# A change to a kernel

A Trainium2 kernel in raw Bass. Each change is traced through the code before it is run; then its result is given, and at the end why.

## The inputs

From the reference program:

~~~python
kernel_name = 'mk_vit_tower_cls_d1_tok_img256_r4_778c12'
~~~

The reference program's inputs, by name, type and shape:

~~~text
x: float32 [32, 1, 224, 224]
cls_tok: float32 [1, 1, 64]
L0_tok_W: float32 [64, 49]
L0_tok_b: float32 [64]
L0_tok_pos: float32 [1, 1024, 64]
L0_attn_dt: float32 [64, 16]
L0_attn_B_w: float32 [16, 64]
L0_attn_C_w: float32 [64, 16]
L0_attn_conv_w: float32 [64, 1, 4]
L0_attn_conv_b: float32 [64]
L0_attn_in_w: float32 [128, 64]
L0_attn_in_b: float32 [128]
L0_attn_out_w: float32 [64, 64]
L0_attn_out_b: float32 [64]
L0_attn_gamma: float32 [64]
L0_attn_beta: float32 [64]
L0_ffn_ln1_w: float32 [64]
L0_ffn_ln2_w: float32 [64]
L0_ffn_wq: float32 [64, 64]
L0_ffn_wk: float32 [32, 64]
L0_ffn_wv: float32 [32, 64]
L0_ffn_wo: float32 [64, 64]
L0_ffn_router_w: float32 [8, 64]
L0_ffn_w1: float32 [8, 170, 64]
L0_ffn_w2: float32 [8, 64, 170]
L0_ffn_w3: float32 [8, 170, 64]
~~~

## The kernel

This version passes the check below. Parts that the changes do not touch are left out, as marked.

~~~python
from contextlib import ExitStack
import concourse.bass as bass
from concourse import mybir
F32 = mybir.dt.float32
BF16 = mybir.dt.bfloat16
F16 = mybir.dt.float16
ALU = mybir.AluOpType
ACT = mybir.ActivationFunctionType
AX_X = mybir.AxisListType.X
P = 128
D = 64
IMG, PATCH = 224, 7
# ... lines 13 to 20 left out
NH, NKV, HD = 4, 2, 16
QK = (NH + NKV) * HD
TILES = 8
# ... lines 24 to 30 left out
    kind, e = UNITS[i]
    return e if kind == "e" else NE + e
def unit_rows(i):
    kind, e = UNITS[i]
# ... lines 35 to 40 left out
START = 8
# ... lines 42 to 58 left out
def shape_constants():
    import numpy as np
    c = np.zeros((P, C_END), np.float32)
# ... lines 62 to 101 left out
def lay_out(a):
    import numpy as np
    def both(w):
        n, m = w.shape
        out = np.zeros((2 * n, 2 * m), np.float32)
# ... lines 107 to 114 left out
    early = (np.zeros((P, EARLY_END), np.float32), EARLY)
    late = (np.zeros((P, LATE_END), np.float32), LATE)
    vec = np.zeros((P, 32), np.float32)
# ... lines 118 to 152 left out
    for name in ("w1", "w3"):
        w, raw = a["L0_ffn_" + name], np.zeros((P, SLOTS * P), np.float32)
# ... lines 155 to 169 left out
        def sb(name, cols, dt=F32):
            return ctx.enter_context(nc.sbuf_tensor(name, [P, cols], dt))
# ... lines 172 to 198 left out
        self.psum = ctx.enter_context(nc.psum_tensor("psum", [P, 8, 512], F32))
        self.bank = [self.psum[:, i, :] for i in range(8)]
# ... lines 201 to 214 left out
def mix_order(pairs):
    order = []
    for s in range(-2, pairs + QUAD + 1):
# ... lines 218 to 220 left out
        step = [("embed", s + 2), ("mean", s + 1), ("scale", s)]
        step += {0: [("decay", g)], 2: [("c", p + 2), ("out", p), ("out", p + 1), ("gated", p + 2), ("gated", p + 3),
                     ("take_out", p), ("take_out", p + 1)],
                 3: [("out", p + 2), ("out", p + 3), ("take_out", p + 2), ("take_out", p + 3)]}.get(back, [])
        step += [("res", s), ("xp", s), ("var", s + 1)]
        step += [("states", g)] if back == 1 else []
        step.append(("conv", s - 1))
        step += {0: [("scan", g)], 1: [("c", p), ("gated", p), ("gated", p + 1)]}.get(back, [])
        by_group = ("decay", "scan", "states")
        order += [(kind, x) for kind, x in step if 0 <= x < (pairs // QUAD if kind in by_group else pairs)]
        order += [("first", n) for n in FIRST_AT.get(s, ())]
    return order
FIRST_PRODUCTS = (1, 4, 8, 10, 15, 17, 20, 22)
def mix_slots(pairs):
    products = []
    for kind, x in mix_order(pairs):
        if kind in ("embed", "mean", "res", "xp", "var", "decay", "out"):
# ... lines 238 to 245 left out
    earlier = {key: products[u - 4] if u >= 4 else None for u, key in enumerate(products)}
    return slot, earlier
def mix(nc, chip, dram, images):
    pairs = images // 2
    h_dram, o_dram = dram["h"], dram["mixed"]
    order = mix_order(pairs)
    slot, earlier = mix_slots(pairs)
    with ExitStack() as ctx:
        def sem(name):
            return ctx.enter_context(nc.semaphore(name))
# ... lines 256 to 271 left out
        names = """embed_ready h_ready mean_ready xc_ready sq_ready var_ready log_ready rstd_ready u_ready
            res_ready gate_ready xp_summed xp_ready conv_steps xconv_ready dt_ready decay_ready b_ready
            scan_ready bx_ready states_ready carried_ready y_ready c_ready g_ready out_ready o_ready
            stats_ready""".split()
# ... lines 276 to 285 left out
        def _(sp):
# ... lines 287 to 296 left out
            for kind, p in order:
# ... lines 298 to 326 left out
        def _(act):
            act.wait_ge(early_loaded, 16)
            for kind, x in order:
# ... lines 330 to 374 left out
        def _(dve):
# ... lines 376 to 379 left out
            for kind, x in order:
# ... lines 381 to 387 left out
                elif kind == "mean":
# ... lines 389 to 391 left out
                    dve.tensor_tensor(halves(xc[x % H_RING][:, :]), halves(h[x % H_RING][:, 1:T]),
                                      product(("mean", x)), ALU.subtract).then_inc(s["xc_ready"], 1)
# ... lines 394 to 420 left out
                elif kind == "states":
# ... lines 422 to 424 left out
                    dve.tensor_tensor(states[:, 1:], states[:, 1:], scan[:, :], ALU.subtract).then_inc(s["y_ready"], 1)
# ... lines 426 to 445 left out
                elif kind == "first" and x in (2, 7, 12, 13, 14, 18, 19, 21, 23, 24, 25, 26):
                    dve.wait_ge(first, x - 1)
                    if x == 2:
                        ins = dve.tensor_tensor(f_xc, chip.pos[:, 0:1], one_column(1), ALU.subtract)
# ... lines 450 to 467 left out
        def _(pe):
# ... lines 469 to 471 left out
            def slot_free(key):
                if earlier[key] is not None:
                    kind, x = earlier[key]
# ... lines 475 to 493 left out
            for kind, x in order:
# ... lines 495 to 548 left out
def normalize(nc, chip, dram, images):
    turns = images // 4
    with ExitStack() as ctx:
        counts = []
        def sem(name):
            counts.append(ctx.enter_context(nc.semaphore(name)))
            return counts[-1]
# ... lines 556 to 561 left out
        own, both, spread, var = small("own", 2), small("both", 1), small("spread", 1), small("var", 1)
# ... lines 563 to 572 left out
        rows_loaded, cleared, prepared, peaks = sem("rows_loaded"), sem("n_cleared"), sem("prepared"), sem("peaks")
        names = """scaled_ready h_ready mean_ready xc_ready sq_ready var_ready log_ready rstd_ready
            log2_ready norms_ready z_ready hn_ready""".split()
        s = {name: sem("n_" + name) for name in names}
        bank = chip.bank
# ... lines 578 to 582 left out
        def _(sp):
# ... lines 584 to 586 left out
            def store(i):
# ... lines 588 to 604 left out
            for i in range(turns - 1):
# ... lines 606 to 608 left out
                store(i)
            store(turns - 1)
# ... lines 611 to 613 left out
        def _(pool):
            pool.memset(ones[:, :], 1.0).then_inc(cleared, 1)
        @block.tensor
        def _(pe):
# ... lines 618 to 627 left out
            for i in range(turns):
# ... lines 629 to 636 left out
                if i == 2:
                    pe.wait_ge(prepared, START + 13)
                    pe.transpose(bank[7][0:2, 0:P], largest[:, :], chip.const(C_IDENT)).then_inc(peaks, 1)
                    pe.wait_ge(cleared, START + 1)
# ... lines 641 to 676 left out
        def _(dve):
            def prepare(i):
# ... lines 679 to 684 left out
                elif i in (1, 2):
# ... lines 686 to 691 left out
                    dve.tensor_reduce(largest[:, k:k + 1], w[:, :], AX_X, ALU.max)
                    dve.tensor_reduce(smallest[:, k:k + 1], w[:, :], AX_X, ALU.min).then_inc(prepared, 1)
                    if k == 1:
# ... lines 695 to 698 left out
                        dve.tensor_reduce(peak[0:2, :], bank[7][0:2, 0:P], AX_X, ALU.max).then_inc(prepared, 1)
# ... lines 700 to 711 left out
                elif i in (4, 5):
# ... lines 713 to 717 left out
                    dve.scalar_tensor_tensor(to[:, half:], rows_of[k][:, :], by, to[:, 0:half], ALU.mult, ALU.subtract)\
# ... lines 719 to 723 left out
            dve.tensor_tensor(spread[:, :], own[:, 0:1], both[:, :], ALU.subtract).then_inc(batch, 1)
# ... lines 725 to 734 left out
            dve.tensor_tensor(chip.v("bn_b"), chip.v("beta"), both[:, :], ALU.subtract).then_inc(batch, 1)
            for i in range(turns):
# ... lines 737 to 741 left out
                for k in range(2):
                    dve.wait_ge(s["mean_ready"], START + n[k])
                    dve.tensor_tensor(thirds(xc[k][:, :]), thirds(h[k][:, :]), chip.thirds(3 * k), ALU.subtract)\
# ... lines 745 to 753 left out
HI, MID, LO = range(3)
Q_TERMS = (HI, HI, MID, HI, LO, MID)
K_TERMS = (HI, MID, HI, LO, HI, MID)
TERMS = len(Q_TERMS)
SPLIT = TERMS * HD
BIASED = SPLIT + 3
M_COLS = TILES * NH + 1
# ... lines 761 to 771 left out
    return [(c, j, max(lo, P * j), hi - max(lo, P * j))
            for c, (lo, hi) in enumerate(Q_CHUNKS) for j in range(9) if P * j < hi]
MAX_ITEMS = max_items()
SETS = prob_sets()
N_MAX, N_SETS = len(MAX_ITEMS), len(SETS)
DIAGONAL_SETS = [t for t, (c, j, _, _) in enumerate(SETS) if P * j >= Q_CHUNKS[c][0] and j < TILES]
def diagonal_alone(q):
    tile, _, heads, first, n, _ = MAX_ITEMS[q]
    return tile < TILES and heads == 1 and first + n == P * (tile + 1)
LAST_SET = [max(t for t, x in enumerate(SETS) if x[0] == c) for c in range(3)]
RING = 8
def value_groups():
    groups, first = [], 0
    for last in LAST_SET:
        while first <= last:
            alone = first == last
            groups.append([first] if alone else [first, first + 1])
            first = groups[-1][-1] + 1
    return groups
VALUE_GROUPS = value_groups()
def attention_tasks(images):
    tasks = {}
    def task(engine, key, cost, order, *after, lands=0.0):
        tasks[key] = (engine, cost, order, [x for x in after if x is not None], lands)
    def back(kind, m, x, per, n):
        at = m * per + x - n
        return (kind, *divmod(at, per)) if at >= 0 else None
    def earlier(kind, m, n, x=0):
        return (kind, m - n, x) if m >= n else None
# ... lines 801 to 808 stand in the diff
                 earlier("split", m, 1, 1) if c == 0 else None)
# ... lines 810 to 828 stand in the diff
        for t in range(N_SETS):
            c, j, _, n = SETS[t]
            masked = 2 if P * j >= Q_CHUNKS[c][0] and j < TILES else 0
            for half in range(2):
                x = 2 * t + half
                task("pe", ("score", m, x), 0.02 + 2 * max(n * 0.00042, 0.06) , m + x / (2 * N_SETS),
                     ("place", m, 0) if x == 0 else None, back("exp", m, x, 2 * N_SETS, 2),
                     back("score", m, x, 2 * N_SETS, 1))
                ring = m * N_SETS + t - RING // 2
                freed = ("values", ring // N_SETS, group_of[ring % N_SETS]) if ring >= 0 else None
                task("act", ("exp", m, x), 0.15 + 2 * n * 0.00078, m + x / (2 * N_SETS), ("score", m, x), freed,
                     back("exp", m, x, 2 * N_SETS, 1))
                if masked:
                    task("pool", ("clear", m, x), 0.5, m + x / (2 * N_SETS) - 0.5, ("exp", m, x))
        for g, sets in enumerate(VALUE_GROUPS):
            c = SETS[sets[0]][0]
            first_of_chunk = SETS[sets[0]][1] == 0
            cost = 0.17 + sum(max(SETS[t][3] * 0.00181, 0.12) for t in sets)
            task("pe", ("values", m, g), cost, m + (sets[-1] + 2.5) / N_SETS, ("exp", m, 2 * sets[-1] + 1),
                 *[("clear", m, 2 * t + half) for t in sets if t in DIAGONAL_SETS for half in range(2)],
                 ("take_v", m, 0), back("gather", m, c, 3, 1) if first_of_chunk else None,
                 back("values", m, g, n_groups, 1))
        for c in range(3):
            w = Q_CHUNKS[c][1] - Q_CHUNKS[c][0]
            at = m + (LAST_SET[c] + 2.5) / N_SETS
            task("act", ("gather", m, c), 0.1 + w * 0.00083, at - 0.2, ("values", m, group_of[LAST_SET[c]]),
                 back("norm", m, c, 3, 1))
            task("dve", ("norm", m, c), 0.4 + w * 0.0042, at, ("gather", m, c), back("output", m, c, 3, 1))
# ... lines 857 to 863 stand in the diff
    tasks = attention_tasks(images)
    waiting = {key: len(x[3]) for key, x in tasks.items()}
    users = {}
    for key, x in tasks.items():
        for a in x[3]:
            users.setdefault(a, []).append(key)
    ready = {e: [] for e in ("pe", "dve", "act", "pool", "sp")}
    usable = {key: 0.0 for key in tasks}
    free = {e: 0.0 for e in ready}
    plan = {e: [] for e in ready}
    shared_reader, shared_free = None, 0.0
    for key, n in waiting.items():
        if n == 0:
            ready[tasks[key][0]].append(key)
    left = len(tasks)
    while left:
        best = None
        for e, keys in ready.items():
            for key in keys:
                start = max(free[e], usable[key])
                if key[0] in SHARED_READERS:
                    if shared_reader is not None:
                        continue
                    start = max(start, shared_free)
                rank = (start, tasks[key][2])
                if best is None or rank < best[0]:
                    best = (rank, e, key)
        (start, _), e, key = best
        _, cost, _, _, lands = tasks[key]
# ... lines 893 to 895 left out
        end = start + cost + (0.25 if e == "pe" else 0.15) + lands
# ... lines 897 to 902 left out
            waiting[user] -= 1
            if waiting[user] == 0:
                ready[tasks[user][0]].append(user)
        left -= 1
    return plan
def attend(nc, chip, dram, images):
    bank, psum = chip.bank, chip.psum
    dram["parts"] = nc.dram_tensor("scratch_parts", [2, QK, 3, TP], BF16, kind="Internal").ap()
    dram["shift"] = nc.dram_tensor("scratch_shift", [2, 3 * M_COLS, P], BF16, kind="Internal").ap()
    plan = attention_plan(images)
    shared_uses = [x for x in plan["pe"] if x[0] in SHARED_READERS]
    use_of = {x: n + 1 for n, x in enumerate(shared_uses)}
    with ExitStack() as ctx:
        counts = []
        def sem(name):
            counts.append(ctx.enter_context(nc.semaphore("a_" + name)))
            return counts[-1]
        def sb(name, cols, dt=F32):
            return ctx.enter_context(nc.sbuf_tensor("a_" + name, [P, cols], dt))
        hn = [sb(f"hn{k}", TP) for k in range(2)]
        z = [sb(f"z{k}", TP) for k in range(2)]
        by_cos, by_sin, qk = sb("by_cos", TP), sb("by_sin", TP), sb("qk", TP)
        rest = sb("rest", TP)
        parts = sb("parts", 3 * TP, BF16)
        flat = [sb(f"split{k}", (NH + NKV) * TP, BF16) for k in range(3)]
        split = [x[:, :].rearrange("p (h n) -> p h n", h=NH + NKV) for x in flat]
        values = [sb(f"values{k}", 9 * NKV * 32) for k in range(2)]
        v = [x[:, :].rearrange("p (t g c) -> p t g c", t=9, g=NKV) for x in values]
        probs = [sb(f"probs{r}", 2 * 384) for r in range(RING)]
# ... lines 932 to 947 stand in the diff
        shared_ready, shared_read = sem("shared_ready"), sem("shared_read")
        split_steps = sem("split_steps")
        parts_stored = sem("parts_stored")
        split_loaded = [sem(f"split_loaded{k}") for k in range(3)]
        shift_stored = sem("shift_stored")
        shift_placed = [sem(f"shift_placed{k}") for k in range(3)]
        max_scores, max_taken = sem("max_scores"), sem("max_taken")
        shift_steps = sem("shift_steps")
        scores, exps, summed_sets = sem("scores"), sem("exps"), sem("summed_sets")
        cut = sem("cut")
        unnormed_ready = sem("unnormed_ready")
        turned, inverted, scaled = sem("turned"), sem("inverted"), sem("scaled")
        y_ready = sem("y_ready")
        x2_stored = sem("x2_stored")
        NSPLIT, NSHIFT, SHIFT_DMAS, SPLIT_DMAS, N_CLEARED = 5, 5, 2 * 16, 2 * TERMS * 16, 14
        start_counts(nc, counts)
        block = ctx.enter_context(nc.Block())
        @block.sync
        def _(sp):
            def load_hn(m):
                if m > 1:
                    sp.wait_ge(shared_ready, START + max(use_of["project", m - 2, 0], use_of["turn", m - 2, 5]))
                sp.dma_start(hn[m % 2][0:D, :], bass.AP(dram["hn"].tensor, m * D * TP, [[TP, D], [1, TP]]))\
                  .then_inc(hn_loaded[m % 2], 16)
            def load_z(m):
                if m > 1:
                    sp.wait_ge(shared_read, START + use_of["output", m - 2, 2])
                sp.dma_start(z[m % 2][0:D, :], bass.AP(dram["z"].tensor, m * D * TP, [[TP, D], [1, TP]]))\
                  .then_inc(z_loaded[m % 2], 16)
            def lay_out(m):
                if m > 2:
                    sp.wait_ge(scores, START + (m - 2) * 2 * N_SETS)
                if m > 1:
                    sp.wait_ge(split_loaded[(m - 2) % 3], START + ((m - 2) // 3 + 1) * SPLIT_DMAS)
                sp.wait_ge(split_steps, START + (m + 1) * NSPLIT)
                at, tensor = m % 2 * (QK * 3 * TP), dram["parts"].tensor
                sp.dma_start(bass.AP(tensor, at, [[3 * TP, QK], [1, 3 * TP]]), parts[0:QK, :]).then_inc(parts_stored, 16)
                sp.wait_ge(parts_stored, START + 16 * (m + 1))
                for t in range(TERMS):
                    rows = slice(HD * t, HD * (t + 1))
                    for first, n, term in ((0, NH, Q_TERMS[t]), (NH, NKV, K_TERMS[t])):
                        src = bass.AP(tensor, at + first * HD * 3 * TP + term * TP,
                                      [[3 * TP, HD], [HD * 3 * TP, n], [1, TP]])
                        sp.dma_start(split[m % 3][rows, first:first + n, :], src).then_inc(split_loaded[m % 3], 16)
            def place_shift(m):
                sp.wait_ge(shared_read, START + use_of["shift_rows", m, 0])
                at, tensor = m % 2 * (3 * M_COLS * P), dram["shift"].tensor
                sp.dma_start(bass.AP(tensor, at, [[P, 3 * M_COLS], [1, P]]), shift_row[0:3 * M_COLS, :])\
                  .then_inc(shift_stored, 16)
                sp.wait_ge(shift_stored, START + 16 * (m + 1))
                rows = slice(SPLIT, BIASED)
                sp.dma_start(split[m % 3][rows, 0:NH, 0:L], bass.AP(tensor, at, [[M_COLS * P, 3], [L, NH], [1, L]]))\
                  .then_inc(shift_placed[m % 3], 16)
                sp.dma_start(split[m % 3][rows, 0:NH, L:TP],
                             bass.AP(tensor, at + NH * L + 30, [[M_COLS * P, 3], [32, NH], [1, 2]]))\
                  .then_inc(shift_placed[m % 3], 16)
            def store_x2(m):
                sp.wait_ge(shared_read, START + use_of["output", m, 2])
                sp.dma_start(bass.AP(dram["x2"].tensor, m * D * TP, [[TP, D], [1, TP]]), x2[0:D, :])\
                  .then_inc(x2_stored, 16)
                sp.dma_start(bass.AP(dram["x2"].tensor, (images + m % 2) * D * TP + m // 2, [[TP, D], [1, 1]]),
                             x2[0:D, L:T], allow_slow_non_contiguous=True).then_inc(x2_stored, 16)
            sp.wait_ge(cleared, START + N_CLEARED)
            for kind, m, _ in plan["sp"]:
                if kind == "load_hn":
                    load_hn(m)
                elif kind == "load_z":
                    load_z(m)
                elif kind == "layout":
                    lay_out(m)
                elif kind == "place":
                    place_shift(m)
                elif kind == "store":
                    store_x2(m)
            sp.wait_ge(x2_stored, START + 32 * images)
        @block.gpsimd
        def _(pool):
            for k in range(2):
                pool.memset(values[k][:, 0:TILES * NKV * 32], 1.0).then_inc(cleared, 1)
                pool.memset(values[k][:, TILES * NKV * 32:], 0.0).then_inc(cleared, 1)
            pool.memset(maxima[:, :], -3e38).then_inc(cleared, 1)
            pool.wait_ge(cleared, START + N_CLEARED - 2)
            for k in range(2):
                pool.memset(values[k][0:1, TILES * NKV * 32:], 1.0).then_inc(cleared, 1)
            pool.wait_ge(cleared, START + N_CLEARED)
            p3 = parts[0:QK, :].rearrange("p (a n) -> p a n", a=3)
            def clear_later(m, x):
                t, half = divmod(x, 2)
                pool.wait_ge(exps, START + 2 * m * N_SETS + x + 1)
                block_of = pr[(2 * m * N_SETS + x) % RING][:, :, 0:P]
                pool.affine_select(block_of, block_of, [[0, 2], [1, P]], ALU.is_ge, nothing, 0, -1).then_inc(cut, 1)
            nothing = pool.to_reg(0.0)
            for kind, m, x in plan["pool"]:
                if kind == "clear":
                    clear_later(m, x)
                elif x == 0:
                    pool.wait_ge(shared_read, START + use_of["turn", m, 5])
                    pool.tensor_tensor(qk[0:QK, :], by_cos[0:QK, :], by_sin[0:QK, :], ALU.add).then_inc(split_steps, 1)
                elif x == 1:
                    pool.wait_ge(parts_stored, START + 16 * m)
                    pool.tensor_tensor(p3[:, HI, :], by_cos[0:QK, :], by_sin[0:QK, :], ALU.add).then_inc(split_steps, 1)
                elif x == 2:
                    pool.wait_ge(split_steps, START + m * NSPLIT + 2)
                    pool.tensor_tensor(rest[0:QK, :], qk[0:QK, :], p3[:, HI, :], ALU.subtract).then_inc(split_steps, 1)
                elif x == 3:
                    pool.tensor_tensor(p3[:, MID, :], qk[0:QK, :], p3[:, HI, :], ALU.subtract).then_inc(split_steps, 1)
                else:
                    pool.wait_ge(split_steps, START + m * NSPLIT + 4)
                    pool.tensor_tensor(p3[:, LO, :], rest[0:QK, :], p3[:, MID, :], ALU.subtract).then_inc(split_steps, 1)
        @block.scalar
        def _(act):
            act.wait_ge(cleared, START + N_CLEARED)
            def exponentials(m, x):
                t, half = divmod(x, 2)
                _, j, _, n = SETS[t]
                keys, at = P if j < TILES else 1, m * N_SETS + t
                if at >= RING // 2:
                    act.wait_ge(summed_sets, START + at - RING // 2 + 1)
                act.wait_ge(scores, START + 2 * m * N_SETS + x + 1)
                b = SCORE_BANKS[half]
                act.activation(pr[(2 * at + half) % RING][0:keys, :, 0:n], psum[0:keys, b:b + 2, 0:n], ACT.Exp,
                               scale=HD ** -0.5).then_inc(exps, 1)
            def take_v(m):
                act.wait_ge(shared_ready, START + use_of["project", m, 0])
                if m > 1:
                    act.wait_ge(summed_sets, START + (m - 1) * N_SETS)
                got = shared[:, 0:9 * NKV * HD].rearrange("p (t g c) -> p t g c", t=9, g=NKV)
# ... lines 1075 to 1077 left out
            def take_row(m):
                if m > 0:
                    act.wait_ge(shift_placed[(m - 1) % 3], START + ((m - 1) // 3 + 1) * SHIFT_DMAS)
                act.wait_ge(shared_ready, START + use_of["shift_rows", m, 0])
                act.activation(shift_row[0:3 * M_COLS, :], shared[:, :].bitcast(BF16)[0:3 * M_COLS, 0:P], ACT.Copy)\
                   .then_inc(shared_read, 1)
            def gather(m, c):
                w = Q_CHUNKS[c][1] - Q_CHUNKS[c][0]
                act.wait_ge(summed_sets, START + m * N_SETS + LAST_SET[c] + 1)
                act.wait_ge(turned, START + 3 * m + c)
                act.activation(unnormed[:, 0:w], summed[:, 0:w], ACT.Copy).then_inc(unnormed_ready, 1)
            for kind, m, x in plan["act"]:
                if kind == "exp":
                    exponentials(m, x)
                elif kind == "take_v":
                    take_v(m)
                elif kind == "take_row":
                    take_row(m)
                elif kind == "gather":
                    gather(m, x)
        @block.vector
        def _(dve):
            for k in range(2):
                dve.memset(hn[k][D:P, :], 0.0).then_inc(cleared, 1)
            for k in range(3):
                dve.memset(flat[k][SPLIT:P, NH * TP:], 1.0).then_inc(cleared, 1)
            dve.memset(causal[:, 0:512 - P], 0.0).then_inc(cleared, 1)
            dve.tensor_copy(causal[:, 512 - P:512], chip.const(C_MASK_Q)).then_inc(cleared, 1)
            dve.wait_ge(cleared, START + N_CLEARED)
            def take_turn(m, c):
                third, swapped = divmod(c, 2)
                to, table = (by_sin, C_SIN) if swapped else (by_cos, C_COS)
                cols = slice(third * THIRD, (third + 1) * THIRD)
                if c == 0 and m > 0:
                    dve.wait_ge(split_steps, START + (m - 1) * NSPLIT + 2)
                dve.wait_ge(shared_ready, START + use_of["turn", m, c])
                dve.tensor_tensor(to[0:QK, cols], shared[0:QK, 0:THIRD], chip.const(table, TP)[0:QK, cols], ALU.mult)\
                   .then_inc(shared_read, 1)
            def take_max(m, q):
                tile, h, heads, _, n, part = MAX_ITEMS[q]
                at = m * N_MAX + q
                got = bank[MAX_BANKS[at % 2]]
                dve.wait_ge(max_scores, START + at + 1)
                col = h * TILES + tile
                if diagonal_alone(q):
                    dve.tensor_tensor_reduce(allowed[at % 2][:, 0:n], got[:, 0:n], causal[:, 512 - n:512], 1.0, -3e38,
                                             ALU.add, ALU.max, mx[:, part, col:col + 1]).then_inc(max_taken, 1)
                elif tile < TILES:
                    dve.tensor_reduce(mx[:, part, col:col + (heads - 1) * TILES + 1:TILES],
                                      got[:, 0:heads * n].rearrange("p (h n) -> p h n", h=heads), AX_X, ALU.max)\
                       .then_inc(max_taken, 1)
                else:
                    dve.tensor_reduce(mx[:, part, M_COLS - 1:M_COLS], got[:, 0:n], AX_X, ALU.max).then_inc(max_taken, 1)
            def split_shift(m):
                step = m * NSHIFT
                dve.wait_ge(max_taken, START + (m + 1) * N_MAX)
                if m > 0:
                    dve.wait_ge(shared_ready, START + use_of["shift_rows", m - 1, 0])
                dve.tensor_reduce(shift[:, :], mx.rearrange("p a m -> p m a"), AX_X, ALU.max).then_inc(shift_steps, 1)
                dve.wait_ge(shift_steps, START + step + 1)
                dve.tensor_scalar(sp3[:, HI, :], shift[:, :], -1.0, None, ALU.mult).then_inc(shift_steps, 1)
                dve.wait_ge(shift_steps, START + step + 2)
                dve.scalar_tensor_tensor(shift_rest[:, :], shift[:, :], -1.0, sp3[:, HI, :], ALU.mult, ALU.subtract)\
                   .then_inc(shift_steps, 1)
                dve.wait_ge(shift_steps, START + step + 3)
                dve.tensor_copy(sp3[:, MID, :], shift_rest[:, :]).then_inc(shift_steps, 1)
                dve.wait_ge(shift_steps, START + step + 4)
                dve.tensor_tensor(sp3[:, LO, :], shift_rest[:, :], sp3[:, MID, :], ALU.subtract).then_inc(shift_steps, 1)
            def normalize_chunk(m, c):
                n, w = 3 * m + c, -(-(Q_CHUNKS[c][1] - Q_CHUNKS[c][0]) // 32) * 32
                cells = by_query[:, 0:w].rearrange("p (b r) -> p b r", r=32)
                ratio = den_recip[:, 0:w // 32]
                dve.wait_ge(unnormed_ready, START + n + 1)
                dve.transpose(by_query[:, 0:w], unnormed[:, 0:w]).then_inc(turned, 1)
                dve.wait_ge(turned, START + n + 1)
                dve.reciprocal(ratio, by_query[:, HD:w:32]).then_inc(inverted, 1)
                dve.wait_ge(inverted, START + n + 1)
                dve.tensor_tensor(cells, cells, ratio.unsqueeze(2).to_broadcast([P, w // 32, 32]), ALU.mult)\
                   .then_inc(scaled, 1)
                dve.wait_ge(scaled, START + n + 1)
                if n > 0:
                    dve.wait_ge(shared_ready, START + use_of["output", (n - 1) // 3, (n - 1) % 3])
                dve.transpose(y[:, 0:w], by_query[:, 0:w]).then_inc(y_ready, 1)
            def add_residual(m, c):
                lo, hi = Q_CHUNKS[c]
                dve.wait_ge(shared_ready, START + use_of["output", m, c])
                if c == 0:
                    dve.wait_ge(z_loaded[m % 2], START + (m // 2 + 1) * 16)
                    dve.wait_ge(x2_stored, START + m * 32)
                dve.tensor_tensor(x2[0:D, lo:hi], z[m % 2][0:D, lo:hi], shared[0:D, 0:hi - lo], ALU.add)\
                   .then_inc(shared_read, 1)
            for kind, m, x in plan["dve"]:
                if kind == "turned":
                    take_turn(m, x)
                elif kind == "take":
                    take_max(m, x)
                elif kind == "shift":
                    split_shift(m)
                elif kind == "norm":
                    normalize_chunk(m, x)
                elif kind == "residual":
                    add_residual(m, x)
        @block.tensor
        def _(pe):
            pe.wait_ge(cleared, START + N_CLEARED)
            def turn(m, c):
                third, swapped = divmod(c, 2)
                if c == 0:
                    pe.wait_ge(hn_loaded[m % 2], START + (m // 2 + 1) * 16)
                pe.matmul(shared[0:QK, 0:THIRD], (chip.qk_swapped if swapped else chip.qk_w)[:, :],
                          hn[m % 2][:, third * THIRD:(third + 1) * THIRD], start=True, stop=True)\
                  .then_inc(shared_ready, 1)
            def project_v(m):
                pe.wait_ge(hn_loaded[m % 2], START + (m // 2 + 1) * 16)
                n = NKV * HD
                for t in range(9):
                    keys = P if t < TILES else 2
                    ins = pe.matmul(shared[0:keys, t * n:(t + 1) * n], hn[m % 2][:, t * P:t * P + keys],
                                    chip.v_w[:, :], start=True, stop=True)
                ins.then_inc(shared_ready, 1)
            def turn_shift(m):
                pe.wait_ge(shift_steps, START + (m + 1) * NSHIFT)
                pe.transpose(shared[:, :].bitcast(BF16)[0:3 * M_COLS, 0:P], shift_parts[:, :], chip.ident16[:, :])\
                  .then_inc(shared_ready, 1)
            def output(m, c):
                w = Q_CHUNKS[c][1] - Q_CHUNKS[c][0]
                pe.wait_ge(y_ready, START + 3 * m + c + 1)
                pe.matmul(shared[0:D, 0:w], chip.o_w[:, :], y[:, 0:w], start=True, stop=True).then_inc(shared_ready, 1)
            def score_for_max(m, q):
                tile, h, heads, first, n, _ = MAX_ITEMS[q]
                x, at = split[m % 3], m * N_MAX + q
                if q == 0:
                    pe.wait_ge(split_loaded[m % 3], START + (m // 3 + 1) * SPLIT_DMAS)
# ... lines 1211 to 1226 left out
            def score(m, s):
                t, half = divmod(s, 2)
                c, j, first, n = SETS[t]
                keys, x, at = P if j < TILES else 1, split[m % 3], 2 * m * N_SETS + s
                if s == 0:
                    pe.wait_ge(shift_placed[m % 3], START + (m // 3 + 1) * SHIFT_DMAS)
# ... lines 1233 to 1239 left out
            def weigh_values(m, t):
# ... lines 1241 to 1244 left out
                if t == 0:
                    pe.wait_ge(shared_read, START + use_of["project", m, 0])
                last, at = t in LAST_SET, 2 * (m * N_SETS + t)
                for h in range(NH):
# ... lines 1249 to 1252 left out
                    ins = pe.matmul(summed[32 * h:32 * (h + 1), first - lo:hi - lo], v[m % 2][:, j, h // 2, :],
                                    pr[(at + h // 2) % RING][:, h % 2, 0:n], start=j == 0, stop=last)
                ins.then_inc(summed_sets, 1)
            for kind, m, x in plan["pe"]:
                if (kind, m, x) in use_of and use_of[kind, m, x] > 1:
                    pe.wait_ge(shared_read, START + use_of[kind, m, x] - 1)
                if kind == "score":
                    score(m, x)
                elif kind == "values":
# ... lines 1262 to 1265 left out
                elif kind == "turn":
                    turn(m, x)
                elif kind == "project":
                    project_v(m)
                elif kind == "shift_rows":
# ... lines 1271 to 1303 left out
def experts_order():
    ahead = {10: ("square", 0), 12: ("mean", 0), 13: ("mean", 1), 16: ("norm", 0), 18: ("flat", 0), 19: ("split", 0),
             20: ("split", 1), 22: ("route", 0), 23: ("choose", 0), 27: ("exponents", 0), 42: ("turn_weights", 0)}
    ahead.update({28 + x: ("choose", x) for x in range(1, CHOICES)})
    order = []
    for x in range(AHEAD_STEPS, Y + AHEAD_STEPS):
        order += step_events(x)
        if x in ahead:
            order.append(ahead[x])
    return order
# ... lines 1314 to 1316 left out
E_PROLOGUE = [("square", 0), ("mean", 0), ("mean", 1), ("norm", 0), ("flat", 0), ("split", 0),
              ("split", 1), ("route", 0), ("choose", 0), ("exponents", 0)]
# ... lines 1319 to 1323 left out
def route_and_mix_experts(nc, chip, dram, images):
    bank = chip.bank
# ... lines 1326 to 1330 left out
    with ExitStack() as ctx:
        counts = []
        def sem(name):
            counts.append(ctx.enter_context(nc.semaphore("e_" + name)))
            return counts[-1]
        def sb(name, cols, dt=F32):
            return ctx.enter_context(nc.sbuf_tensor("e_" + name, [P, cols], dt))
# ... lines 1338 to 1354 left out
        cleared = sem("cleared")
        loaded = [sem(f"loaded{k}") for k in range(2)]
        stored = [sem(f"stored{k}") for k in range(2)]
        shared_ready, shared_read = sem("shared_ready"), sem("shared_read")
# ... lines 1359 to 1374 left out
        def use(n, step):
            return n * len(E_SHARED) + (len(E_PROLOGUE_SHARED) + E_SHARED.index(step) + 1)
        def use_first(step):
            return E_PROLOGUE_SHARED.index(step) + 1
# ... lines 1379 to 1425 left out
        def _(pool):
            pool.memset(wparts[:, :], 0.0).then_inc(cleared, 1)
# ... lines 1428 to 1447 left out
        def _(act):
            act.wait_ge(cleared, START + 1)
            def prepare(kind, n, slot, times, at):
# ... lines 1451 to 1461 left out
                else:
                    act.wait_ge(shared_ready, START + at)
# ... lines 1464 to 1471 left out
            def take_spread(n, g, at):
                act.wait_ge(shared_ready, START + at)
# ... lines 1474 to 1503 left out
        def _(dve):
            dve.wait_ge(cleared, START + 1)
# ... lines 1506 to 1510 left out
            def choose(pair, x, at):
# ... lines 1512 to 1516 left out
                if x == 0:
                    raw = shared[:, 0:GR * NE].rearrange("p (g e) -> p g e", e=NE)
                    dve.wait_ge(shared_ready, START + at)
                    then(dve.tensor_reduce(best[:, :], raw, AX_X, ALU.max))
                    dve.wait_ge(chosen, START + before + 1)
                    dve.wait_ge(exp_ready, START + pair)
                    dve.tensor_tensor(lg, raw, to_all(best), ALU.subtract).then_inc(shared_read, 1)
                    return
                dve.wait_ge(chosen, START + before)
                if x == 1:
                    dve.wait_ge(exp_ready, START + pair + 1)
                    then(dve.tensor_reduce(per_group[:, :], pb, AX_X, ALU.add))
                    then(dve.reciprocal(per_group[:, :], per_group[:, :]), 2)
                elif x == 2:
                    then(dve.tensor_tensor(pb, pb, to_all(per_group), ALU.mult))
                    then(dve.tensor_reduce(best[:, :], pb, AX_X, ALU.max), 2)
# ... lines 1533 to 1535 left out
                elif x == 4:
                    then(dve.tensor_reduce(per_group[:, :], oh, AX_X, ALU.max))
                    then(dve.tensor_tensor(oh, oh, to_all(per_group), ALU.is_equal), 2)
                elif x == 5:
                    then(dve.scalar_tensor_tensor(second[:, :], one_hot[:, :], -2.0, prob[:, :], ALU.mult, ALU.add))
                    then(dve.tensor_reduce(best2[:, :], sc, AX_X, ALU.max), 2)
# ... lines 1542 to 1544 left out
                elif x == 7:
                    then(dve.tensor_reduce(per_group[:, :], ot, AX_X, ALU.max))
# ... lines 1547 to 1556 left out
                elif x == 11:
                    then(dve.tensor_tensor(left, w, parts[:, :, 0, 0:16], ALU.subtract))
                    then(dve.tensor_copy(parts[:, :, 1, 0:16], left), 2)
                else:
                    then(dve.tensor_tensor(left, left, parts[:, :, 1, 0:16], ALU.subtract))
                    then(dve.tensor_copy(parts[:, :, 2, 0:16], left), 2)
            def prepare(kind, x, pair, slot, at):
                if kind == "mean":
                    dve.wait_ge(shared_ready, START + at)
# ... lines 1566 to 1575 left out
                else:
                    dve.wait_ge(flat_ready, START + pair * 3 + 2)
                    dve.scalar_tensor_tensor(low[:, :], flat[:, :], X_SCALE, high[:, :], ALU.mult, ALU.subtract)\
# ... lines 1579 to 1595 left out
            for kind, x in E_PROLOGUE:
                if kind in ("mean", "flat", "split"):
# ... lines 1598 to 1604 left out
            for i in range(turns):
                for k in range(2):
                    n = 2 * i + k
                    for kind, x in E_ORDER:
# ... lines 1609 to 1618 left out
                        elif kind in ("mean", "flat", "split"):
# ... lines 1620 to 1632 left out
            dve.tensor_reduce(added[0][:, 0:TW], weighed[0][:, 0:PAIRS * TW].rearrange("p (g n) -> p n g", g=PAIRS),
                              AX_X, ALU.add).then_inc(tail_weighed, 1)
# ... lines 1635 to 1640 left out
        def _(pe):
            pe.wait_ge(cleared, START + 1)
            def step(kind, x, slot, at, pair):
                pe.wait_ge(shared_read, START + at - 1)
                if kind == "mean":
                    pe.wait_ge(squared, START + pair + 1)
                    pe.matmul(shared[:, :], chip.mean, cut(squares, x), start=True, stop=True)\
                      .then_inc(shared_ready, 1)
                elif kind == "route":
# ... lines 1650 to 1653 left out
                    ins.then_inc(shared_ready, 1)
                elif kind == "turn_weights":
# ... lines 1656 to 1659 left out
                    ins.then_inc(shared_ready, 1)
            def spread_out(g, slot, at):
# ... lines 1662 to 1665 left out
                pe.matmul(shared[:, :], chip.spread16[0:96, col:col + P], cut(turned[slot], c)[0:96],
                          start=True, stop=True).then_inc(shared_ready, 1)
# ... lines 1668 to 1726 left out
            for kind, x in E_PROLOGUE:
                if kind in ("mean", "route", "turn_weights"):
                    step(kind, x, 0, use_first((kind, x)), 0)
# ... lines 1730 to 1735 left out
            for i in range(turns):
                for k in range(2):
                    n = 2 * i + k
                    for kind, x in E_ORDER:
# ... lines 1740 to 1752 left out
                        elif kind in ("mean", "route", "turn_weights"):
                            step(kind, x, (k + 1) % 2, use(n, (kind, x)), n + 1)
# ... lines 1755 to 1798 left out
def build(nc, dram):
    images = 2 * dram["patches"].shape[0]
    for name, n in (("h", 0), ("mixed", 0), ("h2", 2), ("z", 1), ("hn", AHEAD), ("x2", 2)):
        dram[name] = nc.dram_tensor("scratch_" + name, [images + n, D, TP], F32, kind="Internal").ap()
# ... lines 1803 to 1808 left out
def kernel(**inputs):
# ... lines 1810 to 1814 left out
    dram = {name: nc.dram_tensor(name, a.shape, mybir.dt.from_np(a.dtype), kind="ExternalInput").ap()
            for name, a in arrays.items()}
    images = 2 * arrays["patches"].shape[0]
    dram["out"] = nc.dram_tensor("out", (images // 2, 2, D, T), F32, kind="ExternalOutput").ap()
# ... lines 1819 to 1821 left out
~~~

## The check

Each version is built for the chip and then run in the instruction-level simulator with its race detector on. The run must end, and the outputs must be finite and agree with the reference within bounds. A version can fail by a data race, a semaphore race, a deadlock, NaN or inf, wrong values, a read of memory that it has not written, or a refusal by the build. The simulator fills memory that was never written with NaN and refuses most reads of bytes that still belong to an earlier tile.

## Change 1, to the kernel above

~~~diff
--- before.py
+++ after.py
@@ -801,8 +801,8 @@
     group_of = {t: g for g, sets in enumerate(VALUE_GROUPS) for t in sets}
     n_groups, last = len(VALUE_GROUPS), N_SETS - 1
     for m in range(images):
-        task("sp", ("load_hn", m, 0), 0.1, m - 3.0, earlier("project", m, 2), earlier("turn", m, 2, 5), lands=5.0)
-        task("sp", ("load_z", m, 0), 0.1, m - 1.0, earlier("residual", m, 2, 2), lands=5.0)
+        task("sp", ("load_hn", m, 0), 0.5, m - 3.0, earlier("project", m, 2), earlier("turn", m, 2, 5), lands=5.0)
+        task("sp", ("load_z", m, 0), 0.6, m - 1.0, earlier("residual", m, 2, 2), lands=5.0)
         for c in range(6):
             task("pe", ("turn", m, c), 0.62, m - 2.75 + c / 9, ("load_hn", m, 0), back("turned", m, c, 6, 1))
             task("dve", ("turned", m, c), 0.43, m - 2.75 + c / 9, ("turn", m, c), back("turned", m, c, 6, 1),
@@ -810,19 +810,19 @@
         for step in range(5):
             task("pool", ("split", m, step), 2.3, m - 1.9 + step / 10,
                  ("split", m, step - 1) if step else ("turned", m, 5), earlier("split", m, 1, 4), earlier("layout", m, 1))
-        task("sp", ("layout", m, 0), 6.0, m - 1.6, ("split", m, 4), earlier("score", m, 3, 2 * N_SETS - 1), lands=6.0)
-        task("pe", ("project", m, 0), 2.5, m - 0.9, ("load_hn", m, 0), earlier("values", m, 2, n_groups - 1))
+        task("sp", ("layout", m, 0), 10.0, m - 3.5, ("split", m, 4), earlier("score", m, 3, 2 * N_SETS - 1), lands=6.0)
+        task("pe", ("project", m, 0), 2.7, m - 0.9, ("load_hn", m, 0), earlier("values", m, 2, n_groups - 1))
         task("act", ("take_v", m, 0), 0.8, m - 0.9, ("project", m, 0))
         for q in range(N_MAX):
             _, _, heads, _, n, _ = MAX_ITEMS[q]
             masks = 0 if diagonal_alone(q) or q >= N_MAX - 3 else heads
             tile = MAX_ITEMS[q][0]
             cols = n if tile == TILES else heads * n
-            order = m - 1.1 + 0.9 * q / N_MAX
+            order = m - 1.3 + 0.9 * q / N_MAX
             task("pe", ("max", m, q), 0.03 + cols * 0.00042 + 0.06 * masks, order, ("layout", m, 0),
                  back("take", m, q, N_MAX, 2), back("max", m, q, N_MAX, 1))
             task("dve", ("take", m, q), 0.08 + cols * 0.00104, order, ("max", m, q), back("take", m, q, N_MAX, 1))
-        task("dve", ("shift", m, 0), 1.6, m - 0.5, ("take", m, N_MAX - 1), earlier("shift_rows", m, 1))
+        task("dve", ("shift", m, 0), 1.6, m - 2.0, ("take", m, N_MAX - 1), earlier("shift_rows", m, 1))
         task("pe", ("shift_rows", m, 0), 0.15, m - 0.9, ("shift", m, 0))
         task("act", ("take_row", m, 0), 0.25, m - 0.9, ("shift_rows", m, 0), earlier("place", m, 1))
         task("sp", ("place", m, 0), 2.6, m - 0.9, ("take_row", m, 0), lands=3.0)
@@ -857,7 +857,7 @@
             task("pe", ("output", m, c), 0.05 + w * 0.00175, at, ("norm", m, c), back("output", m, c, 3, 1))
             task("dve", ("residual", m, c), 0.06 + w * 0.00105, at, ("output", m, c),
                  ("load_z", m, 0) if c == 0 else None, earlier("store", m, 1) if c == 0 else None)
-        task("sp", ("store", m, 0), 0.2, m + 1.0, ("residual", m, 2), lands=3.5)
+        task("sp", ("store", m, 0), 1.7, m + 1.0, ("residual", m, 2), lands=3.5)
     return tasks
 SHARED_READERS = {"turn": "turned", "output": "residual", "project": "take_v", "shift_rows": "take_row"}
 def attention_plan(images):
@@ -932,16 +932,16 @@
         pr = [x[:, :].rearrange("p (h n) -> p h n", h=2) for x in probs]
         maxima = sb("maxima", 3 * M_COLS)
         mx = maxima[:, :].rearrange("p (a m) -> p a m", a=3)
-        shift, shift_rest = sb("shift", M_COLS), sb("shift_rest", M_COLS)
         shift_parts = sb("shift_parts", 3 * M_COLS, BF16)
         sp3 = shift_parts[:, :].rearrange("p (a m) -> p a m", a=3)
         shift_row = sb("shift_row", P, BF16)
         unnormed, by_query, y = sb("unnormed", 384), sb("by_query", 384), sb("y", 384)
-        den_recip = sb("den_recip", 384 // 32)
         x2 = sb("x2", TP)
         allowed, causal = [sb(f"allowed{k}", 512) for k in range(2)], sb("causal", 512)
         MAX_BANKS, SCORE_BANKS, SUM_BANK, SHARED_BANK = (0, 1), (2, 4), 6, 7
         shared, summed = bank[SHARED_BANK], bank[SUM_BANK]
+        spare = summed[:, 384:512]
+        shift, shift_rest, den_recip = spare[:, 0:M_COLS], spare[:, M_COLS:2 * M_COLS], spare[:, 96:96 + 384 // 32]
         cleared = sem("cleared")
         hn_loaded = [sem(f"hn_loaded{k}") for k in range(2)]
         z_loaded = [sem(f"z_loaded{k}") for k in range(2)]
~~~

### Trace

1. Hunks in order.
 - `load_hn`, `load_z`: planner costs 0.1 to 0.5 and 0.6. No buffer.
 - `layout`: cost 6.0 to 10.0, order m-1.6 to m-3.5; `project` cost 2.5 to 2.7; `max`/`take` order m-1.1 to m-1.3; `shift` order m-0.5 to m-2.0. These alter the issue order of the plan.
 - `store`: cost 0.2 to 1.7.
 - `shift`, `shift_rest`, `den_recip` leave SBUF and become views of `spare = summed[:, 384:512]`, in PSUM bank 6 (`SUM_BANK`).

2. Can new costs or orders make a deadlock? `attention_plan` picks only tasks whose `waiting` count is zero, so each engine's list follows the dependencies whatever the costs. The queue waits need to match them.
 - For `lay_out(3)`, `scores >= START + 2*N_SETS` matches `earlier("score", m, 3, 2*N_SETS-1)`. The `split_loaded` wait, on slot 1, concerns layout 1, earlier on the same SP queue.
 - `take_row(m)` waits for `SHIFT_DMAS` of image m-1, which matches `earlier("place", m, 1)`.
 - `split_shift(m)` waits on `shift_rows` of m-1, which is a listed dependency.
 - `use_of` is recomputed from the new PE list, so the shared-bank counts follow any new order.
 No cycle appears in the printed lines. The deciding lines 893-902 are partly left out.

3. Can an earlier layout overwrite a split still being read? `split[m % 3]` for m=3 reuses slot 0 of image 0. The wait on `scores` at START+2*N_SETS requires all of image 0's score increments, and image 0's max matmuls stand before its scores through the shift. `parts` is stored before `parts_stored` reaches 16*(m+1), and the pool's step 1 for the next image waits for 16*m in its own index. The order change leaves these waits in place, so the slot is protected.

4. Could `take(m+1, 0)` now run before `shift(m)` and touch `mx`? No dependency names that pair; both are on the DVE list. The new orders are m-0.3 for the take and m-2.0 for the shift, so at equal start the shift wins by more than before (m-0.1 against m-0.5). An earlier start of the take remains conceivable. Even then the shift is subtracted from all scores of a query and its value cancels in the ratio, as long as it stays near the maximum, but the wait on `max_taken` would not cover that take's write to `mx`. This stays a minor doubt.

5. Shapes of the new views. `M_COLS` = 8*4+1 = 33. In `spare`, `shift` is 0:33, `shift_rest` 33:66, `den_recip` 96:108. Added to 384 these give bank columns 384:417, 417:450 and 480:492, all below 512 and disjoint. `summed[:, 0:w]` has w at most 384, so no address is shared with the sums. All are fp32, 4 bytes per element, at aligned addresses.

6. Operand legality. The Trainium skill's page on PSUM allows VectorE at most one tensor input from PSUM.
 - `tensor_reduce(shift[:, :], mx...)`: PSUM output, SBUF input.
 - `tensor_scalar(sp3[:, HI, :], shift...)`: one PSUM input.
 - `scalar_tensor_tensor(shift_rest, shift, -1.0, sp3[:, HI, :])`: one PSUM input, the other in SBUF.
 - `tensor_tensor(sp3[:, LO, :], shift_rest, sp3[:, MID, :])`: one PSUM input.
 - `reciprocal(ratio, by_query[:, HD:w:32])` writes fp32 to PSUM; the multiply by `ratio` has one PSUM input.
 Only DVE touches the three; no GpSimd or DMA instruction does. Each is legal.

7. Are they written before they are read, and kept? `shift` is reduced with `shift_steps` to step+1 before its reader waits for step+1. `ratio` is written before `inverted` reaches START+n+1. A values matmul with `start=j == 0` clears written-bits over bank 6 in its quadrants, not data. So the bytes survive, and DVE reads do not depend on the bits.

8. Who else uses bank 6 at the same time? PE writes it in `pe.matmul(summed[32 * h:32 * (h + 1), ...])` for h = 0..3, all four quadrants. ACT reads it in `act.activation(unnormed[:, 0:w], summed[:, 0:w], ...)`. The new DVE accesses span 128 partitions, hence the same four quadrants. The skill page on PSUM says two engines in one bank and quadrant at once collide even at disjoint columns, and asks for guards by bank. The question is whether waits separate them.

9. `split_shift(m)`, traced for m=1. Its waits are `max_taken >= START + 2*N_MAX`, `shared_ready` for `shift_rows` of image 0, and its own `shift_steps` from 5 to 9. None names `summed_sets`, `unnormed_ready` or anything else about image 0's values. PE's image 0 values run through the same period: the shift of image 1 is planned at order -1.0 (m-2.0), the values of image 0 from about 2.5/N_SETS upward, with max of image 1 interleaved among them from -0.3. The reduce of image 1 can only start after its takes, which fall during image 0's values. In return, `weigh_values` has no printed wait on `shift_steps`; image 0's values transitively follow only shift 0. So DVE's write of bank 6 and image 0's matmuls are unordered. ACT's `gather(0, c)` waits for `summed_sets` and `turned`, neither of which covers shift 1.

10. `normalize_chunk(m, c)`, traced for m=0, c=0. DVE waits `unnormed_ready >= START+1`, transposes, then runs `reciprocal` into bank 6 after `turned`, and later reads `ratio`. The plan lets the next chunk's first values group go after `("gather", 0, 0)`, which is the same event. The wait lines of `weigh_values` (1241-1252) are left out, but the planned dependency is the gather, not `inverted` or `scaled`. In the old version the reciprocal was in SBUF, so that freedom was harmless. Here PE can write chunk 1 into bank 6 while DVE writes and reads columns 480:492. The same holds at the middle c=1 and at c=2, where the next values belong to image m+1.

11. Weighing. The schedule edits hold, the views are in bounds and legal, and the data is not overwritten by address. The fault met first is bank sharing: `den_recip` and `shift` accesses on DVE against the values matmuls, with no wait on the bank. In image 0's chunk 0 this already arises, and shift 1 repeats it. The remaining uncertainty is whether the detector judges overlap by bank or only by byte. The forecast is a PSUM bank conflict reported as a data race.

Verdict before the run: it fails with a data race (chance of passing: 21 in 100).

### Result

The version failed with a data race.

~~~text
PsumBankConflict: PSUM bank conflict (core 0): DVE WRITE(psum) and the earlier PE WRITE(psum) both use PSUM bank 6, partitions 0-31, and nothing orders them: the earlier instruction is PE instruction #605 and engine DVE is only synchronized with PE instructions through #591.
Prior Instruction I-13412 :  PE Matmult wait:S[a_exps]>=17 out=[dt.float32@psum_set+3072:[[4096, 32], [1, 384]]] in=[dt.float32@a_probs0_set:[[768, 128], [1, 384]], dt.float32@a_values0_set+64:[[576, 128], [1, 32]]] start_tensor_calc=False stop_tensor_calc=False tile_size=(128, 32) tile_position=(0, 0) 
Current Instruction I-8754 : DVE Reciprocal wait:S[a_turned]>=9 out=[dt.float32@psum_set+3552:[[4096, 128], [1, 12]]] in=[dt.float32@a_by_query_set+16:[[384, 128], [32, 12]]]  update:S[a_inverted]++1
~~~

## Trying a fix

Step 10 found it: the DVE reciprocal for image 0, chunk 0 (`a_turned` 9 is START+1) writes offset 3552, bank 6 column 480, `den_recip`. PE matmul #605 writes that bank at 3072; DVE is synchronized only through #591. Step 9's shift views need the same move back to SBUF.

~~~diff
--- before.py
+++ after.py
@@ -941,6 +941,6 @@
         MAX_BANKS, SCORE_BANKS, SUM_BANK, SHARED_BANK = (0, 1), (2, 4), 6, 7
         shared, summed = bank[SHARED_BANK], bank[SUM_BANK]
-        spare = summed[:, 384:512]
-        shift, shift_rest, den_recip = spare[:, 0:M_COLS], spare[:, M_COLS:2 * M_COLS], spare[:, 96:96 + 384 // 32]
+        shift, shift_rest = sb("shift", M_COLS), sb("shift_rest", M_COLS)
+        den_recip = sb("den_recip", 384 // 32)
         cleared = sem("cleared")
         hn_loaded = [sem(f"hn_loaded{k}") for k in range(2)]
~~~

All three scratch views leave bank 6, so no reciprocal, ratio read or shift step meets the values matmuls there. The passing kernel already held these SBUF tensors, so space should suffice. The planner edits stay; their queue waits match the listed dependencies. A `take` of the next image slipping ahead of `shift` could alter `mx`; such an offset cancels in the softmax ratio, but the `max_taken` wait would not cover that write. A pass is likely. Chance of passing: 88 in 100.

The patched version passed the check.

The pass confirms that moving the three scratch tensors back to SBUF removes the bank conflict and that the kept planner edits run with it. This cures the fault and adds no wait. It gives up the placement in bank 6, which is that part of the change in full. No run tested the shift views alone, so their conflict is argued from the code, and the patched version was not run on a chip. The try's remark that an offset cancels holds only while the offset stays near the maximum, as step 4 says. Its claim that the queue waits match the listed dependencies rests partly on left-out lines, such as 1211 to 1226 and 1233 to 1239; the pass bears it out for this plan only.

## Why change 1 failed

The deciding rule, from the message and the Trainium skill's page on PSUM, is that accesses of different engines to PSUM have to be kept apart per bank and quadrant, not per address. Before the change `den_recip` and the shift tensors were in SBUF, so waits that followed only the sums and their gather were enough.

If the two accesses overlap in time a chip is harmed: that page reports `PSUM_COLLISION` and mostly dropped VectorE writes, at disjoint columns too (TensorE write against VectorE write, one host).

The trace in hindsight. The forecast of the failure was right. Step 10 decided it; it rested partly on left-out `weigh_values` lines, and the message confirms the missing order.

Step 9 has slips. "its own `shift_steps` from 5 to 9": for m=1 the waits are START+6 to START+9. "DVE's write of bank 6 and image 0's matmuls are unordered": the takes of image 1 waited on `max_scores`, so values matmuls issued before those max matmuls are ordered. "image 0's values transitively follow only shift 0" is too broad as well: `turn_shift(1)` waits for all of image 1's `shift_steps` on the in-order PE queue, so values issued after it follow shift 1. Only those issued between can be loose. "neither of which covers shift 1" is too broad in the same way: `turned` covers shift 1 where that shift stands before the awaited transpose on the DVE queue, and `summed_sets` covers it where the awaited values stand after `turn_shift(1)`. The first values group holds sets 0 and 1, so its order is 3.5/N_SETS, not 2.5/N_SETS.

Step 10 calls lines 1241-1252 left out, but 1245 to 1248 are printed; their only wait is on `shared_read` at `t == 0`, which does not bear on chunk 1.

The result settles step 11's doubt: the checker judges by bank, since the write lies outside the matmul's columns. The conflict with `shift` is not in the message, and the patched version cannot show it, as `shift` is in SBUF there. On step 4's doubt on `mx`: the patched version kept the new orders and its values agreed within bounds; the values alone do not tell whether a take ever slipped ahead.

To carry over. When scratch moves from SBUF into unused columns of a PSUM bank, check each access to it against every other engine's use of that bank and quadrant, since waits that only protected the other columns need not cover it.
